# A change to a kernel

A Trainium2 kernel in Tile for eight cores. Each change is traced through the code before it is run; then its result is given, and at the end why.

## The inputs

From the reference program:

~~~python
kernel_name = 'mk_cond_resid_d2_seqx_r2_4a87ed'
_drawn_inputs = setup_float32
def setup_float32(seed: int=0):
    np.random.seed(seed)
    _w = jnp.asarray
    def _rec_inputs():
        import jax
        import jax.numpy as jnp
        _rk = jax.random.key(0)
        x = -0.000125 + 0.9999 * jax.random.normal(jax.random.fold_in(_rk, 1), (4, 1024, 512), jnp.float32)
        _lenS = 1024 - jax.random.randint(jax.random.fold_in(_rk, 7), (4,), 0, max(1, 1024 // 4) + 1, jnp.int32)
        _lenS2 = 1024 - jax.random.randint(jax.random.fold_in(_rk, 8), (4,), 0, max(1, 1024 // 4) + 1, jnp.int32)
        cond_1024 = 0.00513981 + 1.0024 * jax.random.normal(jax.random.fold_in(_rk, 11), (4, 512), jnp.float32)
        return (x, cond_1024)
    x, cond_1024 = _rec_inputs()
    def _L0_cond_setup():
        import jax, jax.numpy as jnp
        import numpy as np
        IN_FEATURES = 512
        OUT_FEATURES = 512
        BATCH = 32
        SEQ = 512
        EPS = 1e-08
        key = jax.random.key(0)
        k1, k2, k3 = jax.random.split(key, 3)
        Efou = jax.random.normal(k1, (BATCH, SEQ, IN_FEATURES), dtype=jnp.float32)
        y = jax.random.normal(k2, (BATCH, IN_FEATURES), dtype=jnp.float32)
        weight = jax.random.normal(k3, (IN_FEATURES, OUT_FEATURES), dtype=jnp.float32)
        return {'Efou': Efou, 'y': y, 'weight': weight}
    _L0_cond_all = _L0_cond_setup()
    _L0_cond_in = {k: v for k, v in _L0_cond_all.items() if k in ('weight',)}
    del _L0_cond_all
    def _L1_cond_setup():
        import jax, jax.numpy as jnp
        import numpy as np
        D, HS, HE, E, K = (512, 1024, 512, 8, 2)
        B, T = (4, 512)
        N_SHARED = 1
        key = jax.random.key(0)
        ks = jax.random.split(key, 9)
        g = lambda k, shape, s: jax.random.normal(k, shape, jnp.float32) * s
        return {'x': g(ks[0], (B, T, D), 1.0), 't_emb': g(ks[1], (B, D), 1.0), 'router_W': g(ks[2], (2 * D, E), 0.01), 'router_bias': jnp.zeros((E,), jnp.float32), 'w1': g(ks[3], (D, HS), 0.02), 'w3': g(ks[4], (D, HS), 0.02), 'w2': g(ks[5], (HS, D), 0.02), 'W1e': g(ks[6], (E, D, HE), 0.02), 'W2e': g(ks[7], (E, HE, D), 0.02)}
    _L1_cond_all = _L1_cond_setup()
    _L1_cond_in = {k: v for k, v in _L1_cond_all.items() if k in ('router_W', 'router_bias', 'w1', 'w3', 'w2', 'W1e', 'W2e')}
    del _L1_cond_all
    return {'x': x, 'cond_1024': cond_1024, 'L0_cond_weight': _L0_cond_in['weight'], 'L1_cond_router_W': _L1_cond_in['router_W'], 'L1_cond_router_bias': _L1_cond_in['router_bias'], 'L1_cond_w1': _L1_cond_in['w1'], 'L1_cond_w3': _L1_cond_in['w3'], 'L1_cond_w2': _L1_cond_in['w2'], 'L1_cond_W1e': _L1_cond_in['W1e'], 'L1_cond_W2e': _L1_cond_in['W2e']}
def setup_float32(seed=0):
    import zlib
    import numpy as np
    out = dict(_drawn_inputs(seed))
    spreads = {'L1_cond_router_bias': (0.0, 0.769)}
    factors = {'L1_cond_router_W': 19.985}
    for name, (base, spread) in spreads.items():
        noise = np.random.default_rng([zlib.crc32(name.encode()), seed]).standard_normal(out[name].shape)
        drawn = base * np.exp(spread * noise) if base else spread * noise
        out[name] = jnp.asarray(drawn.astype(out[name].dtype))
    for name, factor in factors.items():
        out[name] = (out[name] * factor).astype(out[name].dtype)
    return out
def setup_inputs():
    return {k: jnp.asarray(v).astype(jnp.bfloat16) for k, v in setup_float32(0).items()}
~~~

## The kernel

This version passes the check below.

~~~python
from contextlib import ExitStack
from concourse import bass, mybir
from concourse.libnrt import PhysicalAddress, get_dma_mask_from_physical, logical_to_physical_core_id
BF = mybir.dt.bfloat16
F32 = mybir.dt.float32
U32 = mybir.dt.uint32
I32 = mybir.dt.int32
ALU = mybir.AluOpType
ACTF = mybir.ActivationFunctionType
AX = mybir.AxisListType
T = 512
NT = 4
K = 4
MAXT = 15
BASET = 10
def input_shard_spec():
    return {
        "x": (("core_a", "core_b"), "hbm", None),
        "cond_1024": (("core_a", "core_b"), None),
    }
def kernel(tc, ins, outs):
    nc = tc.nc
    x, cond = ins["x"], ins["cond_1024"]
    out = outs[0]
    W1d, W2d = ins["L1_cond_W1e"], ins["L1_cond_W2e"]
    xd = nc.dram_tensor("x2_rows", [T, 512], BF)
    yd = nc.dram_tensor("y_rows", [MAXT * 128, 512], BF)
    with ExitStack() as es:
        C = es.enter_context(tc.sbuf_pool(name="const", bufs=1))
        W = es.enter_context(tc.sbuf_pool(name="work", bufs=2))
        R = es.enter_context(tc.sbuf_pool(name="routed", bufs=3))
        G = es.enter_context(tc.sbuf_pool(name="gathered", bufs=BASET))
        PS = es.enter_context(tc.psum_pool(name="ps", bufs=3))
        PT = es.enter_context(tc.psum_pool(name="pt", bufs=2))
        PY = es.enter_context(tc.psum_pool(name="py", bufs=2))
        PI = es.enter_context(tc.psum_pool(name="pi", bufs=1))
        xn = C.tile([128, NT, 512], BF, name="xn")
        w0 = C.tile([128, K, 512], BF, name="w0")
        c4 = C.tile([4, 128], BF, name="c4")
        nc.scalar.dma_start(out=c4[:], in_=cond[0, :].rearrange("(k p) -> k p", p=128))
        for j in range(2):
            nc.sync.dma_start(out=xn[:, 2 * j:2 * j + 2, :],
                              in_=x[0, 256 * j:256 * j + 256, :].rearrange("(i p) c -> p i c", p=128))
        for j in range(2):
            nc.scalar.dma_start(out=w0[:, 2 * j:2 * j + 2, :],
                                in_=ins["L0_cond_weight"][256 * j:256 * j + 256, :].rearrange("(k p) c -> p k c", p=128))
        rw = C.tile([128, 8, 8], BF, name="rw")
        nc.sync.dma_start(out=rw[:], in_=ins["L1_cond_router_W"].rearrange("(k p) e -> p k e", p=128))
        rb = C.tile([128, 8], BF, name="rb")
        nc.sync.dma_start(out=rb[:], in_=ins["L1_cond_router_bias"][:].unsqueeze(0).to_broadcast([128, 8]))
        w1 = C.tile([128, K, 1024], BF, name="w1")
        w3 = C.tile([128, K, 1024], BF, name="w3")
        for j in range(2):
            s = slice(512 * j, 512 * j + 512)
            nc.sync.dma_start(out=w1[:, :, s], in_=ins["L1_cond_w1"][:, s].rearrange("(k p) c -> p k c", p=128))
            nc.sync.dma_start(out=w3[:, :, s], in_=ins["L1_cond_w3"][:, s].rearrange("(k p) c -> p k c", p=128))
        w2 = C.tile([128, 8, 512], BF, name="w2")
        nc.sync.dma_start(out=w2[:], in_=ins["L1_cond_w2"].rearrange("(k p) c -> p k c", p=128))
        wz = C.tile([128, 512], BF, name="wz")
        nc.vector.memset(wz[:], 0.0)
        ident = C.tile([128, 128], BF, name="ident")
        nc.gpsimd.memset(ident[:], 1.0)
        nc.gpsimd.affine_select(out=ident[:], in_=ident[:], pattern=[[1, 128]], compare_op=ALU.is_equal,
                                fill=0.0, base=0, channel_multiplier=-1)
        ones1 = C.tile([128, 1], BF, name="ones1")
        nc.vector.memset(ones1[:], 1.0)
        onesM = C.tile([128, 128], BF, name="onesM")
        nc.vector.memset(onesM[:], 1.0)
        mhalf = C.tile([128, K], F32, name="mhalf")
        nc.vector.memset(mhalf[:], -0.5)
        def iota(name, shape, pattern, base=0, cm=0, dt=F32):
            t = C.tile(shape, dt, name=name)
            nc.gpsimd.iota(t[:], pattern=pattern, base=base, channel_multiplier=cm,
                           allow_small_or_imprecise_dtypes=True)
            return t
        wu = PY.tile([128, 512], F32, name="py")
        for _ in range(8):
            nc.tensor.matmul(wu[:, :], wz[:, 0:128], wz[:, :], start=True, stop=True)
        cps = PI.tile([128, K], BF, name="pi")
        nc.tensor.transpose(cps[:, :], c4[:, :], ident[:4, :4])
        cT = C.tile([128, K], F32, name="cT")
        nc.vector.tensor_copy(cT[:], cps[:, :])
        ys = C.tile([128, K], F32, name="ys")
        nc.vector.tensor_scalar(out=ys[:], in0=cT[:], scalar1=float(512.0 ** -0.5), scalar2=None, op0=ALU.mult)
        cB = C.tile([128, K, 128], BF, name="cB")
        for k in range(K):
            nc.vector.tensor_copy(cB[:, k, :], cT[:, k:k + 1].to_broadcast([128, 128]))
        we = C.tile([128, K, 512], BF, name="we")
        sq = C.tile([128, K, 512], BF, name="sq")
        for k in range(K):
            nc.vector.tensor_scalar(out=we[:, k, :], in0=w0[:, k, :], scalar1=ys[:, k:k + 1], scalar2=None, op0=ALU.mult)
            nc.scalar.activation(sq[:, k, :], w0[:, k, :], ACTF.Square, scale=ys[:, k:k + 1])
        iota8 = iota("iota8", [128, 8], [[1, 8]])
        iotaS = iota("iotaS", [128, 128], [[1, 128]], base=1, dt=BF)
        tneg = iota("tneg", [128, MAXT], [[-128, MAXT]], base=1)
        iotaT = iota("iotaT", [1, MAXT], [[1, MAXT]])
        thr = iota("thr", [128, 8, 4], [[0, 8], [128, 4]])
        MV = C.tile([128, NT, 2], BF, name="MV")
        nc.gpsimd.iota(MV[:, :, 0:1], pattern=[[0, NT], [0, 1]], base=0, channel_multiplier=1,
                       allow_small_or_imprecise_dtypes=True)
        nc.gpsimd.iota(MV[:, :, 1:2], pattern=[[128, NT], [0, 1]], base=0, channel_multiplier=0,
                       allow_small_or_imprecise_dtypes=True)
        tri = C.tile([128, 128], BF, name="tri")
        nc.gpsimd.affine_select(out=tri[:], in_=onesM[:], pattern=[[1, 128]], compare_op=ALU.is_gt,
                                fill=0.0, base=0, channel_multiplier=-1)
        ut = C.tile([128, 8, 8], F32, name="ut")
        nc.gpsimd.memset(ut[:], 1.0)
        nc.gpsimd.affine_select(out=ut[:], in_=ut[:], pattern=[[1, 8], [-1, 8]], compare_op=ALU.is_ge,
                                fill=0.0, base=0, channel_multiplier=0)
        xT = C.tile([128, K, T], BF, name="xT")
        for k in range(K):
            tp = PT.tile([128, T], BF, name="pt")
            for i in range(NT):
                nc.tensor.transpose(tp[:, i * 128:(i + 1) * 128], xn[:, i, k * 128:(k + 1) * 128], ident[:])
            if k % 2:
                nc.scalar.copy(xT[:, k, :], tp[:, :])
            else:
                nc.vector.tensor_copy(xT[:, k, :], tp[:, :])
        vps = PI.tile([128, K], F32, name="pi")
        for o in range(K):
            for k in range(K):
                nc.tensor.matmul(vps[:, o:o + 1], sq[:, k, o * 128:(o + 1) * 128], ones1[:, :], start=k == 0, stop=k == K - 1)
        ve = C.tile([128, K], F32, name="ve")
        nc.vector.tensor_scalar(out=ve[:], in0=vps[:, :], scalar1=1e-8, scalar2=None, op0=ALU.add)
        d = C.tile([128, K], F32, name="d")
        nc.gpsimd.tensor_tensor(out=d[:], in0=ve[:], in1=mhalf[:], op=ALU.pow)
        lp = PY.tile([128, NT, 8], F32, name="py")
        x2T = C.tile([128, K, T], BF, name="x2T")
        for o in range(K):
            p = PS.tile([128, T], F32, name="ps")
            for k in range(K):
                nc.tensor.matmul(p[:, :], we[:, k, o * 128:(o + 1) * 128], xT[:, k, :], start=k == 0, stop=k == K - 1)
            nc.vector.scalar_tensor_tensor(out=x2T[:, o, :], in0=p[:, :], scalar=d[:, o:o + 1], in1=xT[:, o, :],
                                           op0=ALU.mult, op1=ALU.add)
        for i in range(NT):
            for k in range(K):
                nc.tensor.matmul(lp[:, i, :], cB[:, k, :], rw[:, 4 + k, :], start=k == 0, stop=False)
            for k in range(K):
                nc.tensor.matmul(lp[:, i, :], x2T[:, k, i * 128:(i + 1) * 128], rw[:, k, :], start=False, stop=k == K - 1)
        s = C.tile([128, NT, 8], F32, name="s")
        nc.scalar.activation(s[:], lp[:, :, :], ACTF.Sigmoid)
        x2n = C.tile([128, NT, 512], BF, name="x2n")
        for i in range(NT):
            tp = PT.tile([128, 512], BF, name="pt")
            for k in range(K):
                nc.tensor.transpose(tp[:, k * 128:(k + 1) * 128], x2T[:, k, i * 128:(i + 1) * 128], ident[:])
            nc.scalar.copy(x2n[:, i, :], tp[:, :])
        nc.sync.dma_start(out=xd[:, :].rearrange("(i p) c -> p i c", p=128), in_=x2n[:])
        V = nc.vector
        rbf = C.tile([128, 8], F32, name="rbf")
        V.tensor_copy(rbf[:], rb[:])
        sel = C.tile([128, NT, 8], F32, name="sel")
        V.tensor_tensor(out=sel[:], in0=s[:], in1=rbf[:].unsqueeze(1).to_broadcast([128, NT, 8]), op=ALU.add)
        m8 = C.tile([128, NT, 8], F32, name="m8")
        ix = C.tile([128, NT, 8], U32, name="ix")
        for i in range(NT):
            V.max(m8[:, i, :], sel[:, i, :])
        for i in range(NT):
            V.max_index(ix[:, i, :], m8[:, i, :], sel[:, i, :])
        ixf = C.tile([128, 2, NT], F32, name="ixf")
        V.tensor_copy(ixf[:], ix[:, :, 0:2].rearrange("p i k -> p k i"))
        OH = C.tile([128, 2, NT, 8], F32, name="OH")
        for k in range(2):
            V.tensor_tensor(out=OH[:, k], in0=iota8[:].unsqueeze(1).to_broadcast([128, NT, 8]),
                            in1=ixf[:, k].unsqueeze(2).to_broadcast([128, NT, 8]), op=ALU.is_equal)
        M = C.tile([128, NT, 8], BF, name="M")
        V.tensor_tensor(out=M[:], in0=OH[:, 0], in1=OH[:, 1], op=ALU.add)
        rk = PS.tile([128, NT, 8], F32, name="ps")
        ct = PS.tile([128, 8], F32, name="ps")
        for i in range(NT):
            nc.tensor.matmul(ct[:, :], onesM[:], M[:, i, :], start=i == 0, stop=i == NT - 1)
        for i in range(NT):
            nc.tensor.matmul(rk[:, i, :], tri[:], M[:, i, :], start=True, stop=i == 0)
            for j in range(i):
                nc.tensor.matmul(rk[:, i, :], onesM[:], M[:, j, :], start=False, stop=j == i - 1)
        cnt = C.tile([128, 8], F32, name="cnt")
        V.tensor_copy(cnt[:], ct[:, :])
        gt = C.tile([128, 8, 4], F32, name="gt")
        V.tensor_tensor(out=gt[:], in0=cnt[:].unsqueeze(2).to_broadcast([128, 8, 4]), in1=thr[:], op=ALU.is_gt)
        nv = C.tile([128, 2, 8], F32, name="nv")
        V.reduce_sum(nv[:, 0, :], gt[:], axis=AX.X)
        V.tensor_scalar(out=nv[:, 1, :], in0=cnt[:], scalar1=0.0, scalar2=None, op0=ALU.is_gt)
        cq = C.tile([128, 2, 8, 8], F32, name="cq")
        cum = C.tile([128, 2, 8], F32, name="cum")
        for j in range(2):
            V.tensor_tensor(out=cq[:, j], in0=ut[:], in1=nv[:, j, :].unsqueeze(1).to_broadcast([128, 8, 8]), op=ALU.mult)
        V.reduce_sum(cum[:], cq[:], axis=AX.X)
        regs = C.tile([1, 32], I32, name="regs")
        le = C.tile([1, 8, 8], F32, name="le")
        V.tensor_tensor(out=le[:], in0=cum[0:1, 1, :].unsqueeze(1).to_broadcast([1, 8, 8]),
                        in1=iota8[0:1, :].unsqueeze(2).to_broadcast([1, 8, 8]), op=ALU.is_le)
        ea = C.tile([1, 8], F32, name="ea")
        V.reduce_sum(ea[:], le[:], axis=AX.X)
        V.tensor_scalar(out=regs[:, 16:24], in0=ea[:], scalar1=7.0, scalar2=None, op0=ALU.min)
        V.tensor_copy(regs[:, 24:26], cum[0:1, :, 7])
        excl = C.tile([128, 8], F32, name="excl")
        V.tensor_tensor(out=excl[:], in0=cum[:, 0, :], in1=nv[:, 0, :], op=ALU.subtract)
        spos = C.tile([128, NT, 8], F32, name="spos")
        V.scalar_tensor_tensor(out=spos[:], in0=excl[:].unsqueeze(1).to_broadcast([128, NT, 8]), scalar=128.0,
                               in1=rk[:, :, :], op0=ALU.mult, op1=ALU.add)
        sp2 = C.tile([128, 2, NT, 8], F32, name="sp2")
        for k in range(2):
            V.tensor_tensor(out=sp2[:, k], in0=OH[:, k], in1=spos[:], op=ALU.mult)
        slot = C.tile([128, 2, NT], F32, name="slot")
        V.reduce_sum(slot[:], sp2[:], axis=AX.X)
        dp = C.tile([128, 2, NT, MAXT], F32, name="dp")
        for k in range(2):
            V.tensor_tensor(out=dp[:, k], in0=slot[:, k].unsqueeze(2).to_broadcast([128, NT, MAXT]),
                            in1=tneg[:].unsqueeze(1).to_broadcast([128, NT, MAXT]), op=ALU.add)
        hh = C.tile([128, 2, NT, MAXT], F32, name="hh")
        V.scalar_tensor_tensor(out=hh[:], in0=dp[:], scalar=128.0, in1=dp[:], op0=ALU.is_le, op1=ALU.mult)
        q = C.tile([128, NT, MAXT], F32, name="q")
        V.tensor_tensor(out=q[:], in0=hh[:, 0], in1=hh[:, 1], op=ALU.max)
        la = C.tile([1, MAXT, 8], F32, name="la")
        V.tensor_tensor(out=la[:], in0=cum[0:1, 0, :].unsqueeze(1).to_broadcast([1, MAXT, 8]),
                        in1=iotaT[:].unsqueeze(2).to_broadcast([1, MAXT, 8]), op=ALU.is_le)
        V.tensor_tensor(out=la[:], in0=la[:], in1=nv[0:1, 1, :].unsqueeze(1).to_broadcast([1, MAXT, 8]), op=ALU.mult)
        at = C.tile([1, MAXT], F32, name="at")
        V.reduce_sum(at[:], la[:], axis=AX.X)
        lasta = C.tile([1, 1], F32, name="lasta")
        V.tensor_scalar(out=lasta[:], in0=cum[0:1, 1, 7:8], scalar1=-1.0, scalar2=None, op0=ALU.add)
        V.tensor_scalar(out=regs[:, 0:MAXT], in0=at[:], scalar1=lasta[:], scalar2=None, op0=ALU.min)
        sloti = C.tile([128, 2, NT], I32, name="sloti")
        V.tensor_copy(sloti[:], slot[:])
        W1s = C.tile([128, 8, K, 512], BF, name="W1s")
        W2s = C.tile([128, 8, K, 512], BF, name="W2s")
        nact = nc.sync.value_load(regs[0:1, 25:26])
        for a in range(8):
            ev = nc.sync.value_load(regs[0:1, 16 + a:17 + a], min_val=0, max_val=7)
            kw = {"cond": nact > a} if a else {}
            nc.sync.dma_start(out=W1s[:, a], in_=W1d[bass.ds(ev, 1)].rearrange("o (k p) c -> p (o k) c", p=128), **kw)
            nc.sync.dma_start(out=W2s[:, a], in_=W2d[bass.ds(ev, 1)].rearrange("o (k p) c -> p (o k) c", p=128), **kw)
        def tile_gather(t):
            P = R.tile([128, NT, 128], BF, name="P")
            for i in range(NT):
                V.tensor_scalar(out=P[:, i, :], in0=iotaS[:], scalar1=q[:, i, t:t + 1], scalar2=None, op0=ALU.is_equal)
            ip = PI.tile([128, 2], F32, name="pi")
            for i in range(NT):
                nc.tensor.matmul(ip[:, :], P[:, i, :], MV[:, i, :], start=i == 0, stop=i == NT - 1)
            idf = R.tile([128, 1], F32, name="idf")
            V.reduce_sum(idf[:], ip[:, :], axis=AX.X)
            idx = G.tile([128, 1], I32, name="idx")
            V.tensor_copy(idx[:], idf[:])
            xg = G.tile([128, 512], BF, name="xg")
            nc.gpsimd.indirect_dma_start(xg[:], None, xd[:, :], bass.IndirectOffsetOnAxis(ap=idx[:, :1], axis=0))
            return xg
        def transposed(src, name):
            tp = PT.tile([128, K, 128], BF, name="pt")
            for k in range(K):
                nc.tensor.transpose(tp[:, k, :], src[:, k * 128:(k + 1) * 128], ident[:])
            dst = R.tile([128, K, 128], BF, name=name)
            V.tensor_copy(dst[:], tp[:, :, :])
            return dst
        def tile_compute(t, xg):
            if t == 0:
                wa, wb = W1s[:, 0:1], W2s[:, 0:1]
            else:
                v = nc.tensor.value_load(regs[0:1, t:t + 1], min_val=0, max_val=min(t, 7))
                wa = W1s[:, bass.ds(v, 1)]
                wb = W2s[:, bass.ds(v, 1)]
            xgT = transposed(xg, "xgT")
            ph = PY.tile([128, 512], F32, name="py")
            for k in range(K):
                nc.tensor.matmul(ph[:, :], xgT[:, k, :], wa[:, :, k, :], start=k == 0, stop=k == K - 1)
            he = R.tile([128, 512], BF, name="he")
            nc.scalar.activation(he[:], ph[:, :], ACTF.Gelu)
            heT = transposed(he, "heT")
            py = PY.tile([128, 512], F32, name="py")
            for h in range(K):
                nc.tensor.matmul(py[:, :], heT[:, h, :], wb[:, :, h, :], start=h == 0, stop=h == K - 1)
            y = R.tile([128, 512], BF, name="y")
            nc.any.tensor_copy(y[:], py[:, :])
            nc.sync.dma_start(out=yd[t * 128:(t + 1) * 128, :], in_=y[:])
        got = [tile_gather(t) for t in range(BASET)]
        for t in range(BASET):
            tile_compute(t, got[t])
        ntv = nc.values_load(regs[0:1, 24:25])
        with tc.If(ntv > BASET):
            got = [tile_gather(t) for t in range(BASET, MAXT)]
            for t in range(BASET, MAXT):
                tile_compute(t, got[t - BASET])
        g = C.tile([128, 8, T], BF, name="g")
        for h in range(8):
            p1 = PS.tile([128, T], F32, name="ps")
            for k in range(K):
                nc.tensor.matmul(p1[:, :], w1[:, k, h * 128:(h + 1) * 128], x2T[:, k, :], start=k == 0, stop=k == K - 1)
            p3 = PS.tile([128, T], F32, name="ps")
            for k in range(K):
                nc.tensor.matmul(p3[:, :], w3[:, k, h * 128:(h + 1) * 128], x2T[:, k, :], start=k == 0, stop=k == K - 1)
            th = W.tile([128, T], F32, name="th")
            nc.scalar.activation(th[:], p1[:, :], ACTF.Tanh, scale=0.5)
            h3 = W.tile([128, T], BF, name="h3")
            nc.scalar.activation(h3[:], p3[:, :], ACTF.Copy, scale=0.5)
            sl = W.tile([128, T], BF, name="sl")
            V.scalar_tensor_tensor(out=sl[:], in0=th[:], scalar=1.0, in1=p1[:, :], op0=ALU.add, op1=ALU.mult)
            nc.gpsimd.tensor_tensor(out=g[:, h, :], in0=h3[:], in1=sl[:], op=ALU.mult)
        gq = C.tile([128, 2, NT, 8], F32, name="gq")
        for k in range(2):
            V.tensor_tensor(out=gq[:, k], in0=OH[:, k], in1=s[:], op=ALU.mult)
        ss = C.tile([128, 2, NT], F32, name="ss")
        V.reduce_sum(ss[:], gq[:], axis=AX.X)
        dn = C.tile([128, NT], F32, name="dn")
        V.tensor_tensor(out=dn[:], in0=ss[:, 0], in1=ss[:, 1], op=ALU.add)
        ok = C.tile([128, NT], F32, name="ok")
        V.tensor_scalar(out=ok[:], in0=dn[:], scalar1=1e-9, scalar2=None, op0=ALU.is_gt)
        hf = C.tile([128, NT], F32, name="hf")
        V.tensor_scalar(out=hf[:], in0=ok[:], scalar1=-0.5, scalar2=0.5, op0=ALU.mult, op1=ALU.add)
        rc = C.tile([128, NT], F32, name="rc")
        V.tensor_scalar(out=rc[:], in0=dn[:], scalar1=1e-9, scalar2=None, op0=ALU.add)
        V.reciprocal(rc[:], rc[:])
        V.tensor_tensor(out=rc[:], in0=rc[:], in1=ok[:], op=ALU.mult)
        gate = C.tile([128, 2, NT], F32, name="gate")
        for k in range(2):
            V.tensor_tensor(out=gate[:, k], in0=ss[:, k], in1=rc[:], op=ALU.mult)
            V.tensor_tensor(out=gate[:, k], in0=gate[:, k], in1=hf[:], op=ALU.add)
        dg = C.tile([128, 2, NT, 128], BF, name="dg")
        for i in range(NT):
            for k in range(2):
                V.tensor_scalar(out=dg[:, k, i, :], in0=ident[:], scalar1=gate[:, k, i:i + 1], scalar2=None, op0=ALU.mult)
        mine = [C.tile([128, 512], BF, name=f"mine{i}") for i in range(NT)]
        every = [C.tile([128, 7, 512], BF, name=f"every{i}") for i in range(NT)]
        for i in range(NT):
            yc = []
            for k in range(2):
                t = R.tile([128, 512], BF, name=f"yc{k}")
                nc.gpsimd.indirect_dma_start(t[:], None, yd[:, :],
                                             bass.IndirectOffsetOnAxis(ap=sloti[:, k, i:i + 1], axis=0))
                yc.append(t)
            p = PS.tile([128, 512], F32, name="ps")
            for h in range(8):
                nc.tensor.matmul(p[:, :], g[:, h, i * 128:(i + 1) * 128], w2[:, h, :], start=h == 0, stop=False)
            for k in range(2):
                nc.tensor.matmul(p[:, :], dg[:, k, i, :], yc[k][:], start=False, stop=k == 1)
            V.scalar_tensor_tensor(out=mine[i][:], in0=p[:, :], scalar=1.0 / 3.0, in1=x2n[:, i, :],
                                   op0=ALU.mult, op1=ALU.add)
        ov = out[:, :, :].flatten().rearrange("(r i p c) -> i p r c", r=8, i=NT, p=128)
        with tc.collective(replica_groups=[list(range(8))], shared_outs=[e[:] for e in every], sems=NT) as cc:
            for arm in tc.SwitchCoreId([mybir.EngineType.Pool], n=128):
                rank = arm.logical % 8
                root = logical_to_physical_core_id(arm.logical - rank, arm.node_id_4, trn_type="TRN2")
                if rank:
                    to = PhysicalAddress.from_phys(root, arm.node_id_4)
                    mask = get_dma_mask_from_physical(arm.pa.phys, root)
                    for i in range(NT):
                        cc.remote_dma(every[i][:, rank - 1, :], mine[i][:], remote_sem=cc.sems[i], pid=to.pnc,
                                      routing_id=to.rid, dma_engine_mask=mask)
                else:
                    cc.wait_entry_barrier(synchronizes=[])
                    inc = 0
                    for r in range(1, 8):
                        src = logical_to_physical_core_id(arm.logical + r, arm.node_id_4, trn_type="TRN2")
                        inc += bin(get_dma_mask_from_physical(src, root)).count("1")
                    for i in range(NT):
                        cc.wait_inc(cc.sems[i], inc, acquire=[every[i][:]])
        pid = nc.sync.partition_id()
        with tc.If(pid == 0):
            for i in range(NT):
                nc.sync.dma_start(out=ov[i, :, 0, :], in_=mine[i][:])
                nc.sync.dma_start(out=ov[i, :, 1:8, :], in_=every[i][:])
~~~

## The check

Each version is built for the chip and then run in the instruction-level simulator with its race detector on. The run must end, and the outputs must be finite and agree with the reference within bounds. A version can fail by a data race, a semaphore race, a deadlock, NaN or inf, wrong values, a read of memory that it has not written, or a refusal by the build. The simulator fills memory that was never written with NaN and refuses most reads of bytes that still belong to an earlier tile. Tile gives a tile its slot at its first write; tiles of one tag take their slots in the order in which the code first writes them, while other ready work may be reordered; a deadlock over slots is found when the kernel is built.

## Change 1, to the kernel above

~~~diff
--- before.py
+++ after.py
@@ -29,13 +29,14 @@
         C = es.enter_context(tc.sbuf_pool(name="const", bufs=1))
         W = es.enter_context(tc.sbuf_pool(name="work", bufs=2))
         R = es.enter_context(tc.sbuf_pool(name="routed", bufs=3))
-        G = es.enter_context(tc.sbuf_pool(name="gathered", bufs=BASET))
         PS = es.enter_context(tc.psum_pool(name="ps", bufs=3))
         PT = es.enter_context(tc.psum_pool(name="pt", bufs=2))
         PY = es.enter_context(tc.psum_pool(name="py", bufs=2))
         PI = es.enter_context(tc.psum_pool(name="pi", bufs=1))
-        xn = C.tile([128, NT, 512], BF, name="xn")
-        w0 = C.tile([128, K, 512], BF, name="w0")
+        early = ExitStack()
+        E = early.enter_context(tc.sbuf_pool(name="early", bufs=1))
+        xn = E.tile([128, NT, 512], BF, name="xn")
+        w0 = E.tile([128, K, 512], BF, name="w0")
         c4 = C.tile([4, 128], BF, name="c4")
         nc.scalar.dma_start(out=c4[:], in_=cond[0, :].rearrange("(k p) -> k p", p=128))
         for j in range(2):
@@ -45,9 +46,9 @@
             nc.scalar.dma_start(out=w0[:, 2 * j:2 * j + 2, :],
                                 in_=ins["L0_cond_weight"][256 * j:256 * j + 256, :].rearrange("(k p) c -> p k c", p=128))
         rw = C.tile([128, 8, 8], BF, name="rw")
-        nc.sync.dma_start(out=rw[:], in_=ins["L1_cond_router_W"].rearrange("(k p) e -> p k e", p=128))
+        nc.scalar.dma_start(out=rw[:], in_=ins["L1_cond_router_W"].rearrange("(k p) e -> p k e", p=128))
         rb = C.tile([128, 8], BF, name="rb")
-        nc.sync.dma_start(out=rb[:], in_=ins["L1_cond_router_bias"][:].unsqueeze(0).to_broadcast([128, 8]))
+        nc.scalar.dma_start(out=rb[:], in_=ins["L1_cond_router_bias"][:].unsqueeze(0).to_broadcast([128, 8]))
         w1 = C.tile([128, K, 1024], BF, name="w1")
         w3 = C.tile([128, K, 1024], BF, name="w3")
         for j in range(2):
@@ -74,22 +75,40 @@
                            allow_small_or_imprecise_dtypes=True)
             return t
         wu = PY.tile([128, 512], F32, name="py")
-        for _ in range(8):
-            nc.tensor.matmul(wu[:, :], wz[:, 0:128], wz[:, :], start=True, stop=True)
+        def warm(n):
+            for _ in range(n):
+                nc.tensor.matmul(wu[:, :], wz[:, 0:128], wz[:, :], start=True, stop=True)
+        warm(6)
+        dummy = C.tile([128, 1], F32, name="dummy")
+        nc.scalar.activation(dummy[:], wz[:, 0:1], ACTF.Sigmoid)
         cps = PI.tile([128, K], BF, name="pi")
         nc.tensor.transpose(cps[:, :], c4[:, :], ident[:4, :4])
+        warm(2)
         cT = C.tile([128, K], F32, name="cT")
         nc.vector.tensor_copy(cT[:], cps[:, :])
         ys = C.tile([128, K], F32, name="ys")
         nc.vector.tensor_scalar(out=ys[:], in0=cT[:], scalar1=float(512.0 ** -0.5), scalar2=None, op0=ALU.mult)
+        xT = C.tile([128, K, T], BF, name="xT")
+        for k in range(K):
+            tp = PT.tile([128, T], BF, name="pt")
+            for i in range(NT):
+                nc.tensor.transpose(tp[:, i * 128:(i + 1) * 128], xn[:, i, k * 128:(k + 1) * 128], ident[:])
+            if k % 2:
+                nc.scalar.copy(xT[:, k, :], tp[:, :])
+            else:
+                nc.vector.tensor_copy(xT[:, k, :], tp[:, :])
+        warm(4)
+        we = E.tile([128, K, 512], BF, name="we")
+        sq = E.tile([128, K, 512], BF, name="sq")
+        for k in range(K):
+            nc.vector.tensor_scalar(out=we[:, k, :], in0=w0[:, k, :], scalar1=ys[:, k:k + 1], scalar2=None, op0=ALU.mult)
+            if k % 2:
+                nc.vector.tensor_tensor(out=sq[:, k, :], in0=we[:, k, :], in1=we[:, k, :], op=ALU.mult)
+            else:
+                nc.scalar.activation(sq[:, k, :], w0[:, k, :], ACTF.Square, scale=ys[:, k:k + 1])
         cB = C.tile([128, K, 128], BF, name="cB")
         for k in range(K):
-            nc.vector.tensor_copy(cB[:, k, :], cT[:, k:k + 1].to_broadcast([128, 128]))
-        we = C.tile([128, K, 512], BF, name="we")
-        sq = C.tile([128, K, 512], BF, name="sq")
-        for k in range(K):
-            nc.vector.tensor_scalar(out=we[:, k, :], in0=w0[:, k, :], scalar1=ys[:, k:k + 1], scalar2=None, op0=ALU.mult)
-            nc.scalar.activation(sq[:, k, :], w0[:, k, :], ACTF.Square, scale=ys[:, k:k + 1])
+            nc.gpsimd.tensor_copy(cB[:, k, :], cT[:, k:k + 1].to_broadcast([128, 128]))
         iota8 = iota("iota8", [128, 8], [[1, 8]])
         iotaS = iota("iotaS", [128, 128], [[1, 128]], base=1, dt=BF)
         tneg = iota("tneg", [128, MAXT], [[-128, MAXT]], base=1)
@@ -107,15 +126,6 @@
         nc.gpsimd.memset(ut[:], 1.0)
         nc.gpsimd.affine_select(out=ut[:], in_=ut[:], pattern=[[1, 8], [-1, 8]], compare_op=ALU.is_ge,
                                 fill=0.0, base=0, channel_multiplier=0)
-        xT = C.tile([128, K, T], BF, name="xT")
-        for k in range(K):
-            tp = PT.tile([128, T], BF, name="pt")
-            for i in range(NT):
-                nc.tensor.transpose(tp[:, i * 128:(i + 1) * 128], xn[:, i, k * 128:(k + 1) * 128], ident[:])
-            if k % 2:
-                nc.scalar.copy(xT[:, k, :], tp[:, :])
-            else:
-                nc.vector.tensor_copy(xT[:, k, :], tp[:, :])
         vps = PI.tile([128, K], F32, name="pi")
         for o in range(K):
             for k in range(K):
@@ -145,12 +155,12 @@
             for k in range(K):
                 nc.tensor.transpose(tp[:, k * 128:(k + 1) * 128], x2T[:, k, i * 128:(i + 1) * 128], ident[:])
             nc.scalar.copy(x2n[:, i, :], tp[:, :])
-        nc.sync.dma_start(out=xd[:, :].rearrange("(i p) c -> p i c", p=128), in_=x2n[:])
+            if i % 2:
+                nc.sync.dma_start(out=xd[i * 128 - 128:i * 128 + 128, :].rearrange("(i p) c -> p i c", p=128),
+                                  in_=x2n[:, i - 1:i + 1, :])
         V = nc.vector
-        rbf = C.tile([128, 8], F32, name="rbf")
-        V.tensor_copy(rbf[:], rb[:])
         sel = C.tile([128, NT, 8], F32, name="sel")
-        V.tensor_tensor(out=sel[:], in0=s[:], in1=rbf[:].unsqueeze(1).to_broadcast([128, NT, 8]), op=ALU.add)
+        V.tensor_tensor(out=sel[:], in0=s[:], in1=rb[:].unsqueeze(1).to_broadcast([128, NT, 8]), op=ALU.add)
         m8 = C.tile([128, NT, 8], F32, name="m8")
         ix = C.tile([128, NT, 8], U32, name="ix")
         for i in range(NT):
@@ -160,9 +170,8 @@
         ixf = C.tile([128, 2, NT], F32, name="ixf")
         V.tensor_copy(ixf[:], ix[:, :, 0:2].rearrange("p i k -> p k i"))
         OH = C.tile([128, 2, NT, 8], F32, name="OH")
-        for k in range(2):
-            V.tensor_tensor(out=OH[:, k], in0=iota8[:].unsqueeze(1).to_broadcast([128, NT, 8]),
-                            in1=ixf[:, k].unsqueeze(2).to_broadcast([128, NT, 8]), op=ALU.is_equal)
+        V.tensor_tensor(out=OH[:], in0=iota8[:].unsqueeze(1).unsqueeze(1).to_broadcast([128, 2, NT, 8]),
+                        in1=ixf[:].unsqueeze(3).to_broadcast([128, 2, NT, 8]), op=ALU.is_equal)
         M = C.tile([128, NT, 8], BF, name="M")
         V.tensor_tensor(out=M[:], in0=OH[:, 0], in1=OH[:, 1], op=ALU.add)
         rk = PS.tile([128, NT, 8], F32, name="ps")
@@ -182,8 +191,8 @@
         V.tensor_scalar(out=nv[:, 1, :], in0=cnt[:], scalar1=0.0, scalar2=None, op0=ALU.is_gt)
         cq = C.tile([128, 2, 8, 8], F32, name="cq")
         cum = C.tile([128, 2, 8], F32, name="cum")
-        for j in range(2):
-            V.tensor_tensor(out=cq[:, j], in0=ut[:], in1=nv[:, j, :].unsqueeze(1).to_broadcast([128, 8, 8]), op=ALU.mult)
+        V.tensor_tensor(out=cq[:], in0=ut[:].unsqueeze(1).to_broadcast([128, 2, 8, 8]),
+                        in1=nv[:].unsqueeze(2).to_broadcast([128, 2, 8, 8]), op=ALU.mult)
         V.reduce_sum(cum[:], cq[:], axis=AX.X)
         regs = C.tile([1, 32], I32, name="regs")
         le = C.tile([1, 8, 8], F32, name="le")
@@ -199,14 +208,12 @@
         V.scalar_tensor_tensor(out=spos[:], in0=excl[:].unsqueeze(1).to_broadcast([128, NT, 8]), scalar=128.0,
                                in1=rk[:, :, :], op0=ALU.mult, op1=ALU.add)
         sp2 = C.tile([128, 2, NT, 8], F32, name="sp2")
-        for k in range(2):
-            V.tensor_tensor(out=sp2[:, k], in0=OH[:, k], in1=spos[:], op=ALU.mult)
+        V.tensor_tensor(out=sp2[:], in0=OH[:], in1=spos[:].unsqueeze(1).to_broadcast([128, 2, NT, 8]), op=ALU.mult)
         slot = C.tile([128, 2, NT], F32, name="slot")
         V.reduce_sum(slot[:], sp2[:], axis=AX.X)
         dp = C.tile([128, 2, NT, MAXT], F32, name="dp")
-        for k in range(2):
-            V.tensor_tensor(out=dp[:, k], in0=slot[:, k].unsqueeze(2).to_broadcast([128, NT, MAXT]),
-                            in1=tneg[:].unsqueeze(1).to_broadcast([128, NT, MAXT]), op=ALU.add)
+        V.tensor_tensor(out=dp[:], in0=slot[:].unsqueeze(3).to_broadcast([128, 2, NT, MAXT]),
+                        in1=tneg[:].unsqueeze(1).unsqueeze(1).to_broadcast([128, 2, NT, MAXT]), op=ALU.add)
         hh = C.tile([128, 2, NT, MAXT], F32, name="hh")
         V.scalar_tensor_tensor(out=hh[:], in0=dp[:], scalar=128.0, in1=dp[:], op0=ALU.is_le, op1=ALU.mult)
         q = C.tile([128, NT, MAXT], F32, name="q")
@@ -230,6 +237,27 @@
             kw = {"cond": nact > a} if a else {}
             nc.sync.dma_start(out=W1s[:, a], in_=W1d[bass.ds(ev, 1)].rearrange("o (k p) c -> p (o k) c", p=128), **kw)
             nc.sync.dma_start(out=W2s[:, a], in_=W2d[bass.ds(ev, 1)].rearrange("o (k p) c -> p (o k) c", p=128), **kw)
+        early.close()
+        G = es.enter_context(tc.sbuf_pool(name="gathered", bufs=BASET))
+        g = C.tile([128, 8, T], BF, name="g")
+        def shared_block(h, silu):
+            p1 = PS.tile([128, T], F32, name="ps")
+            for k in range(K):
+                nc.tensor.matmul(p1[:, :], w1[:, k, h * 128:(h + 1) * 128], x2T[:, k, :], start=k == 0, stop=k == K - 1)
+            p3 = PS.tile([128, T], F32, name="ps")
+            for k in range(K):
+                nc.tensor.matmul(p3[:, :], w3[:, k, h * 128:(h + 1) * 128], x2T[:, k, :], start=k == 0, stop=k == K - 1)
+            h3 = W.tile([128, T], BF, name="h3")
+            sl = W.tile([128, T], BF, name="sl")
+            if silu:
+                nc.scalar.activation(sl[:], p1[:, :], ACTF.Silu)
+                nc.scalar.copy(h3[:], p3[:, :])
+            else:
+                th = W.tile([128, T], F32, name="th")
+                nc.scalar.activation(th[:], p1[:, :], ACTF.Tanh, scale=0.5)
+                nc.scalar.activation(h3[:], p3[:, :], ACTF.Copy, scale=0.5)
+                V.scalar_tensor_tensor(out=sl[:], in0=th[:], scalar=1.0, in1=p1[:, :], op0=ALU.add, op1=ALU.mult)
+            nc.gpsimd.tensor_tensor(out=g[:, h, :], in0=h3[:], in1=sl[:], op=ALU.mult)
         def tile_gather(t):
             P = R.tile([128, NT, 128], BF, name="P")
             for i in range(NT):
@@ -271,29 +299,18 @@
             y = R.tile([128, 512], BF, name="y")
             nc.any.tensor_copy(y[:], py[:, :])
             nc.sync.dma_start(out=yd[t * 128:(t + 1) * 128, :], in_=y[:])
+        for h in range(4):
+            shared_block(h, True)
         got = [tile_gather(t) for t in range(BASET)]
         for t in range(BASET):
             tile_compute(t, got[t])
+            if t < 4:
+                shared_block(4 + t, False)
         ntv = nc.values_load(regs[0:1, 24:25])
         with tc.If(ntv > BASET):
             got = [tile_gather(t) for t in range(BASET, MAXT)]
             for t in range(BASET, MAXT):
                 tile_compute(t, got[t - BASET])
-        g = C.tile([128, 8, T], BF, name="g")
-        for h in range(8):
-            p1 = PS.tile([128, T], F32, name="ps")
-            for k in range(K):
-                nc.tensor.matmul(p1[:, :], w1[:, k, h * 128:(h + 1) * 128], x2T[:, k, :], start=k == 0, stop=k == K - 1)
-            p3 = PS.tile([128, T], F32, name="ps")
-            for k in range(K):
-                nc.tensor.matmul(p3[:, :], w3[:, k, h * 128:(h + 1) * 128], x2T[:, k, :], start=k == 0, stop=k == K - 1)
-            th = W.tile([128, T], F32, name="th")
-            nc.scalar.activation(th[:], p1[:, :], ACTF.Tanh, scale=0.5)
-            h3 = W.tile([128, T], BF, name="h3")
-            nc.scalar.activation(h3[:], p3[:, :], ACTF.Copy, scale=0.5)
-            sl = W.tile([128, T], BF, name="sl")
-            V.scalar_tensor_tensor(out=sl[:], in0=th[:], scalar=1.0, in1=p1[:, :], op0=ALU.add, op1=ALU.mult)
-            nc.gpsimd.tensor_tensor(out=g[:, h, :], in0=h3[:], in1=sl[:], op=ALU.mult)
         gq = C.tile([128, 2, NT, 8], F32, name="gq")
         for k in range(2):
             V.tensor_tensor(out=gq[:, k], in0=OH[:, k], in1=s[:], op=ALU.mult)
@@ -313,10 +330,7 @@
         for k in range(2):
             V.tensor_tensor(out=gate[:, k], in0=ss[:, k], in1=rc[:], op=ALU.mult)
             V.tensor_tensor(out=gate[:, k], in0=gate[:, k], in1=hf[:], op=ALU.add)
-        dg = C.tile([128, 2, NT, 128], BF, name="dg")
-        for i in range(NT):
-            for k in range(2):
-                V.tensor_scalar(out=dg[:, k, i, :], in0=ident[:], scalar1=gate[:, k, i:i + 1], scalar2=None, op0=ALU.mult)
+        V.tensor_scalar(out=gate[:], in0=gate[:], scalar1=1.0 / 3.0, scalar2=None, op0=ALU.mult)
         mine = [C.tile([128, 512], BF, name=f"mine{i}") for i in range(NT)]
         every = [C.tile([128, 7, 512], BF, name=f"every{i}") for i in range(NT)]
         for i in range(NT):
@@ -328,10 +342,13 @@
                 yc.append(t)
             p = PS.tile([128, 512], F32, name="ps")
             for h in range(8):
-                nc.tensor.matmul(p[:, :], g[:, h, i * 128:(i + 1) * 128], w2[:, h, :], start=h == 0, stop=False)
-            for k in range(2):
-                nc.tensor.matmul(p[:, :], dg[:, k, i, :], yc[k][:], start=False, stop=k == 1)
-            V.scalar_tensor_tensor(out=mine[i][:], in0=p[:, :], scalar=1.0 / 3.0, in1=x2n[:, i, :],
+                nc.tensor.matmul(p[:, :], g[:, h, i * 128:(i + 1) * 128], w2[:, h, :], start=h == 0, stop=h == 7)
+            pre = W.tile([128, 512], F32, name="pre")
+            V.scalar_tensor_tensor(out=pre[:], in0=yc[0][:], scalar=gate[:, 0, i:i + 1], in1=x2n[:, i, :],
+                                   op0=ALU.mult, op1=ALU.add)
+            V.scalar_tensor_tensor(out=pre[:], in0=yc[1][:], scalar=gate[:, 1, i:i + 1], in1=pre[:],
+                                   op0=ALU.mult, op1=ALU.add)
+            V.scalar_tensor_tensor(out=mine[i][:], in0=p[:, :], scalar=1.0 / 3.0, in1=pre[:],
                                    op0=ALU.mult, op1=ALU.add)
         ov = out[:, :, :].flatten().rearrange("(r i p c) -> i p r c", r=8, i=NT, p=128)
         with tc.collective(replica_groups=[list(range(8))], shared_outs=[e[:] for e in every], sems=NT) as cc:
~~~

### Trace

1. Hunks in order.
 - Pool `G` moves down. A new pool `early` (E, bufs=1) takes `xn` and `w0`, and later `we` and `sq`.
 - The `rw` and `rb` loads move to the scalar queue.
 - `warm(n)` runs 6, 2 and 4 matmuls on `wu` (tag `py`). `dummy` is new.
 - The `xT` block moves up (tag `pt`, bufs=2).
 - `sq` for odd k comes from `we` on VectorE. `cB` is made on GpSimd.
 - The `xd` store is split in two. `rbf` is gone.
 - `OH`, `cq`, `sp2` and `dp` are merged into single 4-dim calls.
 - `early.close()` is followed by opening `G`; `g` moves up; `shared_block` is new (tags `ps`, `h3`, `sl`, `th`).
 - Blocks 0-3 run before the gathers, and blocks 4-7 after `tile_compute` 0-3.
 - `gate` gains a factor 1/3, `dg` is gone, and `pre` (W, fp32) replaces the two gate matmuls.

2. Pool nesting. The entry order is C, W, R, PS, PT, PY, PI, E. `early.close()` closes the last opened pool and then `G` opens, so at exit `es` closes `G` first. Could C still grow after E or G is placed? `g`, `mine` and `every` come from C after `G` opens, and the unchanged code likewise takes every C tile after W, R and G are open. Language-level address assignment happens in scheduling, after tracing. The nesting is last in, first out.

3. Is any E tile used after `early.close()`? `xn` is read by the `xT` transposes. `w0` is read by the `we` multiply and the Square. `sq` is read by the `vps` matmuls, and `we` by the `p` matmuls that feed `x2T`. All of these are traced before the close. New bytes at those addresses are `idx` and `xg`. `xg` for t=0 is a GpSimd DMA reading `xd`; `xd` comes from `x2n`, from `x2T`, from the matmuls on `we`, and `d` comes from `sq`. The `w0` readers precede these in data, and `xT` (all `xn` reads) feeds the same matmuls. `idx` derives from `q`, hence from `s`, hence from all of `x2T`. Data flow alone orders the overlay.

4. Space per partition.
 - C large tiles: `w1`, `w3`, `w2` 24576; `W1s`, `W2s` 65536; `xT`, `x2T`, `x2n` 12288; `g` 8192; `mine` 4096; `every` 28672; `cB` and `wz` 2048. The sum is 145408, and small tiles add about 5500.
 - W: (2048 `th` + 1024 `h3` + 1024 `sl` + 2048 `pre`)·2 = 12288. R: seven 1024-byte tags ·3, about 21600.
 - E is 16384, and G is about 10.5 KiB in the same place.
 - The total is about 201200 against roughly 212992, more than 5 KiB clear. It is below the old total, which held E's tiles, G and `dg` together.

5. `wu` and the `py` tag. `wu` is written by three `warm` calls, all traced before `lp` is written. `lp` takes the second slot and the first `ph` takes `wu`'s. `warm` is never called later, so no slot is held across. `wu` has no reader and `wz` is memset first. `dummy` reads `wz[:, 0:1]`, which is also written.

6. `pi` (bufs=1): `cps` is written, then read by the `cT` copy, and `vps` is written much later. The `warm(2)` between them goes to another bank. `pt`: four `tp` tiles over two slots, each drained by one copy; trip k=2 waits for the k=0 copy on VectorE. That copy needs only its transposes, and `cT` and `ys` before it need only `cps`. No cycle forms.

7. Order inside the `sq` loop. At k=1 `we[:, 1]` is written, then squared into `sq[:, 1]`. At k=3 the same. At k=0 and 2 ScalarE squares `w0·ys`. Values: squaring a bf16-rounded `we` adds a relative error near 2^-8 per term, averaged over 256 terms, so `d` moves by a few 1e-4 or less. This is below the bf16 rounding of `x2T`, and it matches the weights actually multiplied. Could a route flip? A near tie could, but the bf16 path already carries larger noise.

8. GpSimd `cB` copy: source `cT` is SBUF fp32 with step 0 and destination SBUF bf16; PSUM is not touched. Each core works on its own partitions, so the caution in the Trainium skill's GPSIMD Engine Reference about reading another core's partitions does not bite. `d` still reads `ve` and `mhalf`, both SBUF.

9. `xd` stores: i=1 gives rows 0..255 from `x2n[:, 0:2]`; i=3 gives rows 256..511 from `x2n[:, 2:4]`. Together they cover T=512. Each gather reads `xd[:, :]` and depends on both, as the final gathers depend on many `yd` writes.

10. Merged calls.
 - `OH`: `iota8` goes [128,8] to [128,1,1,8] to [128,2,4,8]; `ixf` goes to [128,2,4,1]. Element (k,i,e) compares e with ixf[k,i], as before.
 - `cq`: `ut` is repeated over j, and `nv` has steps 8,0,1, so cq[j,a,b]=ut[a,b]·nv[j,b].
 - `sp2`: `spos` is repeated over k. `dp`: slot[k,i]+tneg[t].
 - Is a fourth dim legal? Each is the partition plus three free dims. The Trainium skill's page on DVE scalar operands gives this instruction three 3-D patterns, while the SBUF page takes partitions from dim 0 separately. If the partition counted among the three, `cq` would not fit, since `nv`'s 8,0,1 does not fold. The SBUF page's 4-D layout consists of element pairs with a separate channel count, which supports counting free dims only.
 - `sel` now reads bf16 `rb` beside fp32 `s`; the conversion is exact.

11. `shared_block`, h=0: `p1` and `p3` take two of three `ps` slots. `ct` and `rk` came earlier, read by `cnt` and `spos`, neither of which needs a later `ps` tile. `p1` is freed by Silu and `p3` by the copy. h=1 takes the third slot and the first freed. `sl` and `h3` have two slots each, freed by the GpSimd multiply. Values: silu(p1)·p3. For h=4..7: (tanh(p1/2)+1)·p1·0.5·p3, which is the same function. g[:, 0..7] is fully written before the final matmuls. Silu is a listed ScalarE function, and accuracy at bf16 output is no concern.

12. Queue cycles. GpSimd holds `g` multiplies 0-3, ten gathers, then multiplies 4-7. The gathers need the two `xd` stores and `idx`, neither waiting on a later multiply. G has ten slots for ten live `xg`, and the `If` reuses them after computes 0-9. The SP expert loads wait for `regs`, made on VectorE before any shared block. The interleaved computes use `py`/`pt` and the shared blocks `ps`, so neither holds what the other awaits.

13. Tail. Formerly (shared + Σ gate·y)/3 + x2n. Now `pre` = yc0·gate0/3 + x2n, then + yc1·gate1/3, then `mine` = p/3 + `pre`. These are equal. `gate` is scaled once, after both k trips, and `ss`, `rc` and `hf` are not reread. `stop=h == 7` closes the group, and only one PSUM input appears per instruction. `pre` in place has identical input and output patterns; all operands start at partition 0. The collective still reads `mine[i]`, fully written.

14. Weighing: no fault was found. The riskiest new access is `xg`/`idx` over E's bytes, closed by the path from `we`, `sq` and `xn` through `x2T` to `xd` and `q`. Remaining doubts are the three-free-dim operand of `cq` and a near-tie route. A pass is the forecast.

Verdict before the run: it passes the check (chance of passing: 85 in 100).

### Result

The version passed the check.

## Why change 1 passed

A near version was refused by the build:

~~~text
ValueError: Not enough space for pool "gathered" with 10.3125 kb per partition, max_allocated=0 in MemoryType.SB. There was 9.875 kb per partition left
Pool allocated at kernel.py:39
~~~

From that version to this one:

~~~diff
--- before.py
+++ after.py
@@ -30,11 +30,12 @@
         W = es.enter_context(tc.sbuf_pool(name="work", bufs=2))
         R = es.enter_context(tc.sbuf_pool(name="routed", bufs=3))
-        G = es.enter_context(tc.sbuf_pool(name="gathered", bufs=BASET))
         PS = es.enter_context(tc.psum_pool(name="ps", bufs=3))
         PT = es.enter_context(tc.psum_pool(name="pt", bufs=2))
         PY = es.enter_context(tc.psum_pool(name="py", bufs=2))
         PI = es.enter_context(tc.psum_pool(name="pi", bufs=1))
-        xn = C.tile([128, NT, 512], BF, name="xn")
-        w0 = C.tile([128, K, 512], BF, name="w0")
+        early = ExitStack()
+        E = early.enter_context(tc.sbuf_pool(name="early", bufs=1))
+        xn = E.tile([128, NT, 512], BF, name="xn")
+        w0 = E.tile([128, K, 512], BF, name="w0")
         c4 = C.tile([4, 128], BF, name="c4")
         nc.scalar.dma_start(out=c4[:], in_=cond[0, :].rearrange("(k p) -> k p", p=128))
@@ -98,6 +99,6 @@
                 nc.vector.tensor_copy(xT[:, k, :], tp[:, :])
         warm(4)
-        we = C.tile([128, K, 512], BF, name="we")
-        sq = C.tile([128, K, 512], BF, name="sq")
+        we = E.tile([128, K, 512], BF, name="we")
+        sq = E.tile([128, K, 512], BF, name="sq")
         for k in range(K):
             nc.vector.tensor_scalar(out=we[:, k, :], in0=w0[:, k, :], scalar1=ys[:, k:k + 1], scalar2=None, op0=ALU.mult)
@@ -237,4 +238,6 @@
             nc.sync.dma_start(out=W1s[:, a], in_=W1d[bass.ds(ev, 1)].rearrange("o (k p) c -> p (o k) c", p=128), **kw)
             nc.sync.dma_start(out=W2s[:, a], in_=W2d[bass.ds(ev, 1)].rearrange("o (k p) c -> p (o k) c", p=128), **kw)
+        early.close()
+        G = es.enter_context(tc.sbuf_pool(name="gathered", bufs=BASET))
         g = C.tile([128, 8, T], BF, name="g")
         def shared_block(h, silu):
~~~

Space was the tightest point. The near version kept `xn`, `w0`, `we` and `sq` in pool `const` for the whole kernel, with `gathered` beside them. These four tiles take 4 · 4096 = 16384 bytes. `gathered` takes 10 · (1024 + 32) = 10560 bytes, the message's 10.3125 kb. Only 9.875 kb was left, so it missed by 448 bytes. The `pre` tiles add 2 · 2048 bytes, against 2048 for the dropped `dg`.

The passing version puts the four tiles in `early` and calls `early.close()` before `G = es.enter_context(...)`. The two pools never coexist, so the peak adds the larger, 16 kb, instead of 26.3125 kb. By the message's figure, 9.875 kb stays free while `early` is open and 15.5625 kb once `gathered` replaces it.

The deciding rule comes from the message with the code: pools open together must fit together. Reusing the bytes would be unsafe if an old reader could run late. All readers of `we`, `sq`, `w0` and `xn` are traced before the close. They feed `x2T`, on which `xd` and `q` depend, and therefore every `idx` and `xg`. The simulator's detector found no fault; the chip was not run.

The trace in hindsight. The forecast was right. Step 4 decided it: the space sum. Step 4 is false in one figure: "small tiles add about 5500". Recounted with 32-byte padding they come to about 7000. The peak is then about 202700 bytes, not "about 201200". The message implies about 202,700 against about 212,800. Its claims "more than 5 KiB clear" and "below the old total" still hold. Step 2 rested on a guess about when addresses are assigned. The result settles two doubts left open in step 14, as far as build and simulator go: `cq` with three free dims builds, and no route changes enough to break the bounds.

To carry over. When new work tiles are added near the SBUF limit, add the pools that are open together in bytes, small tiles padded. Where a pool is closed so that another can take its bytes, check that every reader of the old tiles is traced before the close.
